# A change to a kernel

A Trainium2 kernel in raw Bass. Each change is traced through the code before it is run; then its result is given, and at the end why.

## The inputs

From the reference program:

~~~python
kernel_name = 'mk_flamingo_gated_d1_seqx_r8_b203c1'
~~~

The reference program's inputs, by name, type and shape:

~~~text
x: float32 [8, 128, 256]
ctx_2048: float32 [8, 128, 256]
g_xattn: float32 [1]
g_ffn: float32 [1]
L0_ffn_w1: float32 [1024, 256]
L0_ffn_b1: float32 [1024]
L0_ffn_w2: float32 [256, 1024]
L0_ffn_b2: float32 [256]
~~~

## The kernel

This version passes the check below.

~~~python
from contextlib import ExitStack
import concourse.bass as bass
from concourse import mybir
F32 = mybir.dt.float32
F32R = mybir.dt.float32r
BF16 = mybir.dt.bfloat16
ALU = mybir.AluOpType
ACT = mybir.ActivationFunctionType
P = 128
def flamingo_gated_block(
    nc: bass.Bass,
    x: bass.AP,
    ctx_kv: bass.AP,
    g_xattn: bass.AP,
    g_ffn: bass.AP,
    w1: bass.AP,
    b1: bass.AP,
    w2: bass.AP,
    b2: bass.AP,
    out: bass.AP,
):
    B, D, N = x.shape
    F = w1.shape[0]
    NC = N // P
    FC = F // P
    TOKENS = B * D
    PAIRS = B // 2
    GROUP = 512
    NG = TOKENS // GROUP
    BPG = GROUP // D
    HALF_W = FC // 2
    SM_SCALE = float(D) ** -0.5
    LN_EPS = 1e-5
    QUANT_EPS = 1e-8
    HALF_MEAN = 0.5 / (F * N)
    assert D == P and N == 2 * P and F % (2 * P) == 0 and TOKENS % GROUP == 0
    with ExitStack() as stack:
        def sb(name, shape, dt=F32):
            return stack.enter_context(nc.sbuf_tensor(name, shape, dt))
        def sem(name):
            return stack.enter_context(nc.semaphore(name))
        x_sb = sb("x_sb", [P, B, N])
        c_sb = sb("c_sb", [P, B, N])
        w1_sb = sb("w1_sb", [P, FC, N])
        w2_sb = sb("w2_sb", [P, NC, F])
        b1_sb = sb("b1_sb", [P, FC])
        b2_sb = sb("b2_sb", [P, N])
        gates = sb("gates", [P, 2])
        ident = sb("ident", [P, P])
        ident16 = sb("ident16", [P, P], BF16)
        ones = sb("ones", [P, P])
        neg_half = sb("neg_half", [P, B])
        stats1 = sb("stats1", [P, B, 6])
        mv1 = sb("mv1", [P, B, 2])
        var1 = sb("var1", [P, B])
        rstd1 = sb("rstd1", [P, B])
        q_sb = sb("q_sb", [P, B, N])
        ctxT = sb("ctxT", [P, B, NC, P])
        PR = 3
        probs = sb("probs", [P, PR, NC, N])
        tg = sb("tg", [P, 2])
        x1 = sb("x1", [P, B, N])
        stats2 = sb("stats2", [P, B, 6])
        mv2 = sb("mv2", [P, B, 2])
        var2 = sb("var2", [P, B])
        rstd2 = sb("rstd2", [P, B])
        z_sb = sb("z_sb", [P, B, N])
        zT_hi = sb("zT_hi", [P, NC, TOKENS], F32R)
        zT_lo = sb("zT_lo", [P, NC, TOKENS], F32R)
        w_abs = sb("w_abs", [P, F * N // P], BF16)
        row_abs = sb("row_abs", [P, 2, 2])
        thr = sb("thr", [P, 2])
        neg_thr = sb("neg_thr", [P, 2])
        below = sb("below", [P, F * N // P], BF16)
        t1 = sb("t1", [P, FC, N], BF16)
        t2 = sb("t2", [P, NC, F], BF16)
        w1T = sb("w1T", [P, NC, FC, P], F32R)
        w2T = sb("w2T", [P, FC, N], F32R)
        GR = 3
        act = sb("act", [P, GR, GROUP])
        act_hi = sb("act_hi", [P, NG, FC, GROUP], F32R)
        act_lo = sb("act_lo", [P, NG, FC, GROUP], F32R)
        b2g = sb("b2g", [P, N])
        x1b = sb("x1b", [P, B, N])
        out_sb = q_sb
        banks = [stack.enter_context(nc.psum_tensor(f"bank{i}", [P, 512], F32)) for i in range(8)]
        score_ps = [banks[0], banks[1]]
        pv_ps = [banks[2], banks[3]]
        tr_ps = [banks[4], banks[5]]
        z_ps = [banks[6], banks[7], banks[6], banks[4]]
        mean_ps = banks[7]
        wt_ps = [banks[4], banks[5], banks[5], banks[4]]
        h_ps = [banks[0], banks[1], banks[6], banks[7]]
        NH = len(h_ps)
        o_ps = [banks[2], banks[3]]
        x_loads = [(0, 1), (1, 2), (2, 4), (4, 8)]
        load_of = [next(i for i, (a, b) in enumerate(x_loads) if a <= n < b) for n in range(B)]
        x_in = [sem(f"x_in{i}") for i in range(len(x_loads))]
        c_in = [sem(f"c_in{i}") for i in range(len(x_loads))]
        w1_in, w2_in = sem("w1_in"), sem("w2_in")
        g1_in, g2_in, b1_in, b2_in = sem("g1_in"), sem("g2_in"), sem("b1_in"), sem("b2_in")
        ident_zero, ident_one, ident_ready, const_ready = (
            sem("ident_zero"), sem("ident_one"), sem("ident_ready"), sem("const_ready"))
        stats1_done, mv1_done, var1_done, rstd1_done, q_done = (
            sem("stats1_done"), sem("mv1_done"), sem("var1_done"), sem("rstd1_done"), sem("q_done"))
        ctx_tr, ctxT_done = sem("ctx_tr"), sem("ctxT_done")
        scores_done, probs_done, pv_done = sem("scores_done"), sem("probs_done"), sem("pv_done")
        tg_done, x1_done = sem("tg_done"), sem("x1_done")
        stats2_done, mv2_done, var2_done, rstd2_done, z_done = (
            sem("stats2_done"), sem("mv2_done"), sem("var2_done"), sem("rstd2_done"), sem("z_done"))
        z_tr, zhi_done, zlo_done = sem("z_tr"), sem("zhi_done"), sem("zlo_done")
        abs_done, mean_done, thr_done = sem("abs_done"), sem("mean_done"), sem("thr_done")
        below_done, below2_done, tern_done = sem("below_done"), sem("below2_done"), sem("tern_done")
        h_free, hi2_done = sem("h_free"), sem("hi2_done")
        w_tr, wT_done = sem("w_tr"), sem("wT_done")
        h_done, act_done, hi_done, lo_done = sem("h_done"), sem("act_done"), sem("hi_done"), sem("lo_done")
        b2g_done, x1b_done, o_done, out_done, stored = (
            sem("b2g_done"), sem("x1b_done"), sem("o_done"), sem("out_done"), sem("stored"))
        x_dram = x.rearrange("b d n -> d b n")
        c_dram = ctx_kv.rearrange("b d n -> d b n")
        out_dram = out.rearrange("b d n -> d b n")
        w1_dram = w1.rearrange("(p j) n -> p j n", j=FC)
        b1_dram = b1.rearrange("(p j) -> p j", j=FC)
        w2_dram = w2.rearrange("(c p) f -> p c f", p=P)
        WCOLS = F * N // P
        BELOW_PART = WCOLS // 8
        w1_flat = w1_sb[:, :, :].rearrange("p j n -> p (j n)")
        w2_flat = w2_sb[:, :, :].rearrange("p c f -> p (c f)")
        t1_flat = t1[:, :, :].rearrange("p j n -> p (j n)")
        t2_flat = t2[:, :, :].rearrange("p c f -> p (c f)")
        HI_ON_VECTOR = [u for u in range(FC) if u % 2 == 0]
        hi_count = [sum(v not in HI_ON_VECTOR for v in range(u + 1)) for u in range(NG * FC)]
        block = stack.enter_context(nc.Block())
        @block.sync
        def _(sp):
            def load_batches(i):
                a, b = x_loads[i]
                sp.dma_start(x_sb[:, a:b, :], x_dram[:, a:b, :]).then_inc(x_in[i], 16)
                sp.dma_start(c_sb[:, a:b, :], c_dram[:, a:b, :]).then_inc(c_in[i], 16)
            load_batches(0)
            load_batches(1)
            load_batches(2)
            sp.dma_start(w1_sb[:, :, :], w1_dram).then_inc(w1_in, 16)
            load_batches(3)
            sp.dma_start(w2_sb[:, :, :], w2_dram).then_inc(w2_in, 16)
            sp.dma_start(b1_sb[:, :], b1_dram).then_inc(b1_in, 16)
            sp.dma_start(b2_sb[:, :], b2.partition_broadcast(P)).then_inc(b2_in, 16)
            for b in range(B):
                sp.wait_ge(out_done, b + 1)
                sp.dma_start(out_dram[:, b, :], out_sb[:, b, :]).then_inc(stored, 16)
            sp.wait_ge(stored, 16 * B)
        @block.gpsimd
        def _(pool):
            nc.gpsimd.memset(ident[:, :], 0.0).then_inc(ident_zero, 1)
            nc.gpsimd.memset(neg_half[:, :], -0.5).then_inc(const_ready, 1)
            pool.wait_ge(ident_zero, 1)
            nc.gpsimd.affine_select(out=ident[:, :], in_=ident[:, :], compare_op=ALU.not_equal, fill=1.0,
                                    base=0, pattern=[[-1, P]], channel_multiplier=1).then_inc(ident_one, 1)
            pool.dma_start(gates[:, 0:1], g_xattn.partition_broadcast(P)).then_inc(g1_in, 16)
            pool.dma_start(gates[:, 1:2], g_ffn.partition_broadcast(P)).then_inc(g2_in, 16)
            def rstd(mv, var, r, mv_sem, var_sem, r_sem, a, b):
                pool.wait_ge(mv_sem, b)
                nc.gpsimd.tensor_scalar(var[:, a:b], mv[:, a:b, 1], LN_EPS, None, ALU.add).then_inc(var_sem, b - a)
                pool.wait_ge(var_sem, b)
                pool.wait_ge(const_ready, 1)
                nc.gpsimd.tensor_tensor(r[:, a:b], var[:, a:b], neg_half[:, a:b], ALU.pow).then_inc(r_sem, b - a)
            def below2(h):
                pool.wait_ge(thr_done, 4)
                if h == 0:
                    pool.wait_ge(tern_done, 2)
                part = slice(h * BELOW_PART, (h + 1) * BELOW_PART)
                nc.gpsimd.tensor_scalar(below[:, part], w2_flat[:, part], neg_thr[:, 1:2], None,
                                        ALU.is_lt).then_inc(below2_done, 1)
            for a, b in ((0, 1), (1, 2), (2, 4), (4, 6), (6, 8)):
                rstd(mv1, var1, rstd1, mv1_done, var1_done, rstd1_done, a, b)
            for b in range(B):
                rstd(mv2, var2, rstd2, mv2_done, var2_done, rstd2_done, b, b + 1)
                if b >= B - 2:
                    below2(b - B + 2)
            for h in range(2, WCOLS // BELOW_PART):
                below2(h)
            pool.wait_ge(b2_in, 16)
            pool.wait_ge(tg_done, 1)
            nc.gpsimd.tensor_scalar(b2g[:, :], b2_sb[:, :], tg[:, 1:2], 1.0, ALU.mult, ALU.mult).then_inc(b2g_done, 1)
            pool.wait_ge(b2g_done, 1)
            for b in range(B):
                pool.wait_ge(x1_done, b + 1)
                nc.gpsimd.tensor_tensor(x1b[:, b, :], x1[:, b, :], b2g[:, :], ALU.add).then_inc(x1b_done, 1)
        @block.scalar
        def _(act_e):
            nc.scalar.preload_act_table(ACT.Sigmoid)
            def ctxT_copy(b):
                act_e.wait_ge(ctx_tr, b + 1)
                nc.scalar.activation(ctxT[:, b, :, :], tr_ps[b % 2][:, 0:N].rearrange("p (c v) -> p c v", c=NC),
                                     ACT.Copy).then_inc(ctxT_done, 1)
            def sigmoid(b):
                act_e.wait_ge(scores_done, b + 1)
                if b >= PR:
                    act_e.wait_ge(pv_done, b - PR + 1)
                nc.scalar.activation(probs[:, b % PR, :, :], score_ps[b % 2][:, :].rearrange("p (c m) -> p c m", c=NC),
                                     ACT.Sigmoid, scale=SM_SCALE).then_inc(probs_done, 1)
            def z_hi(k):
                act_e.wait_ge(z_tr, k + 1)
                nc.scalar.activation(
                    zT_hi[:, :, 2 * k * P:(2 * k + 2) * P].rearrange("p c (b t) -> p b c t", b=2),
                    z_ps[k][:, :].rearrange("p (b c t) -> p b c t", b=2, c=NC), ACT.Copy).then_inc(zhi_done, 1)
            def abs_sum(w, i, h, w_sem):
                act_e.wait_ge(w_sem, 16)
                if 2 * i + h:
                    act_e.wait_ge(abs_done, 2 * i + h)
                part = slice(h * WCOLS // 2, (h + 1) * WCOLS // 2)
                nc.scalar.activation(w_abs[:, part], w[:, part], ACT.Abs,
                                     accum_out=row_abs[:, i, h:h + 1]).then_inc(abs_done, 1)
            def wT_copy(dst, i):
                act_e.wait_ge(w_tr, i + 1)
                nc.scalar.activation(dst, wt_ps[i][:, :].bitcast(BF16), ACT.Copy).then_inc(wT_done, 1)
            def gelu(u):
                g, j = divmod(u, FC)
                act_e.wait_ge(h_done, u + 1)
                if u == 0:
                    act_e.wait_ge(b1_in, 16)
                if u >= GR:
                    act_e.wait_ge(lo_done, u - GR + 1)
                first = nc.scalar.activation(act[:, u % GR, :], h_ps[u % NH][:, :], ACT.Gelu, bias=b1_sb[:, j:j + 1])
                first.then_inc(act_done, 1)
                if u not in HI_ON_VECTOR:
                    nc.scalar.activation(act_hi[:, g, j, :], h_ps[u % NH][:, :], ACT.Gelu,
                                         bias=b1_sb[:, j:j + 1]).then_inc(hi_done, 1)
            for s in range(B + 4):
                if s < B:
                    ctxT_copy(s)
                    sigmoid(s)
                if s == 0:
                    act_e.wait_ge(g1_in, 16)
                    act_e.wait_ge(g2_in, 16)
                    nc.scalar.activation(tg[:, :], gates[:, :], ACT.Tanh).then_inc(tg_done, 1)
                if s in (3, 4):
                    abs_sum(w1_flat, 0, s - 3, w1_in)
                if s in (6, 7):
                    abs_sum(w2_flat, 1, s - 6, w2_in)
                if s in (5, 7, 9):
                    z_hi((s - 5) // 2)
                if s == 8:
                    for c in range(NC):
                        wT_copy(w1T[:, c, :, :].rearrange("p j f -> p (j f)"), c)
            for u in range(NG * FC):
                gelu(u)
                if u == 1:
                    z_hi(3)
                if u == FC - 1:
                    for h in range(2):
                        wT_copy(w2T[:, h * HALF_W:(h + 1) * HALF_W, :].rearrange("p j d -> p (j d)"), 2 + h)
        @block.vector
        def _(dve):
            nc.vector.memset(ones[:, :], 1.0).then_inc(const_ready, 1)
            dve.wait_ge(ident_one, 1)
            nc.vector.tensor_copy(ident16[:, :], ident[:, :]).then_inc(ident_ready, 1)
            def ln_stats(src, stats, mv, s_sem, mv_sem, b):
                nc.vector.bn_stats(stats[:, b, :], src[:, b, :]).then_inc(s_sem, 1)
                dve.wait_ge(s_sem, b + 1)
                nc.vector.bn_aggr(mv[:, b, :], stats[:, b, :]).then_inc(mv_sem, 1)
            def stats_x(b):
                dve.wait_ge(x_in[load_of[b]], 16)
                ln_stats(x_sb, stats1, mv1, stats1_done, mv1_done, b)
            def normed(dst, src, mv, r, r_sem, d_sem, b):
                dve.wait_ge(r_sem, b + 1)
                nc.vector.tensor_scalar(dst[:, b, :], src[:, b, :], mv[:, b, 0:1], r[:, b:b + 1],
                                        ALU.subtract, ALU.mult).then_inc(d_sem, 1)
            def q_of(b):
                normed(q_sb, x_sb, mv1, rstd1, rstd1_done, q_done, b)
            def residual1(b):
                dve.wait_ge(pv_done, b + 1)
                dve.wait_ge(tg_done, 1)
                nc.vector.scalar_tensor_tensor(out=x1[:, b, :], in0=pv_ps[b % 2][:, 0:N], scalar=tg[:, 0:1],
                                               in1=x_sb[:, b, :], op0=ALU.mult, op1=ALU.add).then_inc(x1_done, 1)
                dve.wait_ge(x1_done, b + 1)
                ln_stats(x1, stats2, mv2, stats2_done, mv2_done, b)
            def z_of(b):
                normed(z_sb, x1, mv2, rstd2, rstd2_done, z_done, b)
            def z_lo(k):
                dve.wait_ge(zhi_done, k + 1)
                tokens = slice(2 * k * P, (2 * k + 2) * P)
                nc.vector.tensor_tensor(
                    zT_lo[:, :, tokens].rearrange("p c (b t) -> p b c t", b=2),
                    z_ps[k][:, :].rearrange("p (b c t) -> p b c t", b=2, c=NC),
                    zT_hi[:, :, tokens].bitcast(F32).rearrange("p c (b t) -> p b c t", b=2),
                    ALU.subtract).then_inc(zlo_done, 1)
            def threshold(i):
                dve.wait_ge(mean_done, i + 1)
                nc.vector.tensor_scalar(thr[:, i:i + 1], mean_ps[:, 0:1], HALF_MEAN, 0.5 * QUANT_EPS,
                                        ALU.mult, ALU.max).then_inc(thr_done, 1)
                nc.vector.tensor_scalar(neg_thr[:, i:i + 1], mean_ps[:, 0:1], -HALF_MEAN, -0.5 * QUANT_EPS,
                                        ALU.mult, ALU.min).then_inc(thr_done, 1)
            def ternary1(h):
                part = slice(h * WCOLS // 2, (h + 1) * WCOLS // 2)
                dve.wait_ge(thr_done, 2)
                nc.vector.tensor_scalar(below[:, part], w1_flat[:, part], neg_thr[:, 0:1], None,
                                        ALU.is_lt).then_inc(below_done, 1)
                dve.wait_ge(below_done, h + 1)
                nc.vector.scalar_tensor_tensor(out=t1_flat[:, part], in0=w1_flat[:, part], scalar=thr[:, 0:1],
                                               in1=below[:, part], op0=ALU.is_gt,
                                               op1=ALU.subtract).then_inc(tern_done, 1)
            def ternary2(h):
                part = slice(h * WCOLS // 2, (h + 1) * WCOLS // 2)
                dve.wait_ge(thr_done, 4)
                dve.wait_ge(below2_done, (h + 1) * WCOLS // 2 // BELOW_PART)
                nc.vector.scalar_tensor_tensor(out=t2_flat[:, part], in0=w2_flat[:, part], scalar=thr[:, 1:2],
                                               in1=below[:, part], op0=ALU.is_gt,
                                               op1=ALU.subtract).then_inc(tern_done, 1)
            def act_rest(u):
                g, j = divmod(u, FC)
                dve.wait_ge(act_done, u + 1)
                if u in HI_ON_VECTOR:
                    nc.vector.tensor_copy(act_hi[:, g, j, :], act[:, u % GR, :]).then_inc(hi2_done, 1)
                    dve.wait_ge(hi2_done, HI_ON_VECTOR.index(u) + 1)
                else:
                    dve.wait_ge(hi_done, hi_count[u])
                nc.vector.tensor_tensor(act_lo[:, g, j, :], act[:, u % GR, :], act_hi[:, g, j, :].bitcast(F32),
                                        ALU.subtract).then_inc(lo_done, 1)
            def residual2(b):
                dve.wait_ge(o_done, b + 1)
                dve.wait_ge(x1b_done, b + 1)
                nc.vector.scalar_tensor_tensor(out=out_sb[:, b, :], in0=o_ps[b % 2][:, 0:N], scalar=tg[:, 1:2],
                                               in1=x1b[:, b, :], op0=ALU.mult, op1=ALU.add).then_inc(out_done, 1)
            stats_x(0)
            stats_x(1)
            q_of(0)
            stats_x(2)
            stats_x(3)
            q_of(1)
            for s in range(B + 4):
                if s + 2 < B:
                    q_of(s + 2)
                if s < B - 4:
                    stats_x(s + 4)
                if 2 <= s < B + 2:
                    residual1(s - 2)
                if 3 <= s < B + 3:
                    z_of(s - 3)
                if s == 5:
                    threshold(0)
                    ternary1(0)
                    z_lo(0)
                if s == 6:
                    ternary1(1)
                if s == 7:
                    z_lo(1)
                if s == 8:
                    threshold(1)
                if s == 9:
                    z_lo(2)
            for u in range(NG * FC):
                act_rest(u)
                if u == 1:
                    z_lo(3)
                if u in (2, 4):
                    ternary2((u - 2) // 2)
                if u == FC + 3:
                    residual2(0)
                if u == FC + 5:
                    residual2(1)
            for b in range(2, B):
                residual2(b)
        @block.tensor
        def _(pe):
            def ctx_transposes(b):
                pe.wait_ge(c_in[load_of[b]], 16)
                if b >= 2:
                    pe.wait_ge(ctxT_done, b - 1)
                for c in range(NC):
                    mm = nc.tensor.transpose(tr_ps[b % 2][:, c * P:(c + 1) * P], c_sb[:, b, c * P:(c + 1) * P],
                                             ident[:, :])
                mm.then_inc(ctx_tr, 1)
            def scores(b):
                pe.wait_ge(q_done, b + 1)
                if b >= 2:
                    pe.wait_ge(probs_done, b - 1)
                for c in range(NC):
                    mm = nc.tensor.matmul(score_ps[b % 2][:, c * N:(c + 1) * N], q_sb[:, b, c * P:(c + 1) * P],
                                          c_sb[:, b, :], start=True, stop=True)
                mm.then_inc(scores_done, 1)
            def pv(b):
                pe.wait_ge(ctxT_done, b + 1)
                pe.wait_ge(probs_done, b + 1)
                if b >= 2:
                    pe.wait_ge(x1_done, b - 1)
                for c in range(NC):
                    mm = nc.tensor.matmul(pv_ps[b % 2][:, 0:N], ctxT[:, b, c, :], probs[:, b % PR, c, :],
                                          start=(c == 0), stop=(c == NC - 1))
                mm.then_inc(pv_done, 1)
            def z_transposes(k):
                pe.wait_ge(z_done, 2 * k + 2)
                if k == 1:
                    pe.wait_ge(thr_done, 2)
                if k == 2:
                    pe.wait_ge(zlo_done, 1)
                if k == 3:
                    pe.wait_ge(wT_done, 1)
                for b in range(2):
                    for c in range(NC):
                        mm = nc.tensor.transpose(z_ps[k][:, (2 * b + c) * P:(2 * b + c + 1) * P],
                                                 z_sb[:, 2 * k + b, c * P:(c + 1) * P], ident[:, :])
                mm.then_inc(z_tr, 1)
            def mean(i):
                pe.wait_ge(abs_done, 2 * i + 2)
                pe.wait_ge(const_ready, 2)
                if i == 1:
                    pe.wait_ge(zlo_done, 2)
                for h in range(2):
                    mm = nc.tensor.matmul(mean_ps[:, 0:1], ones[:, :], row_abs[:, i, h:h + 1], start=(h == 0),
                                          stop=(h == 1))
                mm.then_inc(mean_done, 1)
            def w1_transposes():
                pe.wait_ge(tern_done, 2)
                pe.wait_ge(ctxT_done, B)
                for c in range(NC):
                    for j in range(FC):
                        mm = nc.tensor.transpose(wt_ps[c][:, :].bitcast(BF16)[:, j * P:(j + 1) * P],
                                                 t1[:, j, c * P:(c + 1) * P], ident16[:, :])
                    mm.then_inc(w_tr, 1)
            def w2_transposes(h):
                pe.wait_ge(tern_done, 4)
                pe.wait_ge(wT_done, 2)
                if h == 1:
                    pe.wait_ge(zlo_done, 4)
                by_slot = t2[:, :, :].rearrange("p c (f j) -> p c j f", j=FC)
                for j in range(HALF_W):
                    for c in range(NC):
                        mm = nc.tensor.transpose(
                            wt_ps[2 + h][:, :].bitcast(BF16)[:, (j * NC + c) * P:(j * NC + c + 1) * P],
                            by_slot[:, c, h * HALF_W + j, :], ident16[:, :])
                mm.then_inc(w_tr, 1)
            def up(u):
                g, j = divmod(u, FC)
                if j == 0:
                    pe.wait_ge(zlo_done, (g + 1) * BPG // 2)
                if u == 0:
                    pe.wait_ge(wT_done, 2)
                if u >= NH:
                    pe.wait_ge(act_done, u - NH + 1)
                    if u - NH not in HI_ON_VECTOR:
                        pe.wait_ge(hi_done, hi_count[u - NH])
                elif u < 2:
                    pe.wait_ge(probs_done, B)
                elif u == 2:
                    pe.wait_ge(zlo_done, 3)
                else:
                    pe.wait_ge(thr_done, 4)
                tokens = slice(g * GROUP, (g + 1) * GROUP)
                for c in range(NC):
                    for k, part in enumerate((zT_hi, zT_lo)):
                        mm = nc.tensor.matmul(h_ps[u % NH][:, :], w1T[:, c, j, :], part[:, c, tokens],
                                              start=(c == 0 and k == 0), stop=(c == NC - 1 and k == 1))
                mm.then_inc(h_done, 1)
            def down(b):
                g, t = divmod(b, BPG)
                pe.wait_ge(lo_done, (g + 1) * FC)
                if b == 0:
                    pe.wait_ge(wT_done, 4)
                    pe.wait_ge(x1_done, B)
                if b >= 2:
                    pe.wait_ge(out_done, b - 1)
                tokens = slice(t * D, (t + 1) * D)
                for j in range(FC):
                    for k, part in enumerate((act_hi, act_lo)):
                        mm = nc.tensor.matmul(o_ps[b % 2][:, 0:N], part[:, g, j, tokens], w2T[:, j, :],
                                              start=(j == 0 and k == 0), stop=(j == FC - 1 and k == 1))
                mm.then_inc(o_done, 1)
            pe.wait_ge(ident_one, 1)
            for s in range(B + 2):
                if s < B:
                    ctx_transposes(s)
                    scores(s)
                if s >= 2:
                    pv(s - 2)
                if s == 5:
                    mean(0)
                if s == 7:
                    pass
                if s == 8:
                    mean(1)
                    pe.wait_ge(ident_ready, 1)
                    w1_transposes()
                if s in (5, 7, 9):
                    z_transposes((s - 5) // 2)
            for u in range(FC):
                up(u)
                if u == 1:
                    z_transposes(3)
            for h in range(2):
                w2_transposes(h)
            up(FC)
            up(FC + 1)
            down(0)
            up(FC + 2)
            up(FC + 3)
            down(1)
            for u in range(FC + 4, 2 * FC):
                up(u)
            for b in range(2, B):
                down(b)
_INS = ["x", "ctx_2048", "g_xattn", "g_ffn", "L0_ffn_w1", "L0_ffn_b1", "L0_ffn_w2", "L0_ffn_b2"]
def kernel(**inputs):
    import numpy as np
    import concourse.bacc as bacc
    from concourse.bass_utils import run_bass_kernel_spmd
    nc = bacc.Bacc("TRN2", target_bir_lowering=False, num_devices=1)
    arrays, args = {}, []
    for name in _INS:
        a = np.ascontiguousarray(inputs[name])
        arrays[f"in_{name}"] = a
        args.append(nc.dram_tensor(f"in_{name}", a.shape, mybir.dt.from_np(a.dtype), kind="ExternalInput").ap())
    shape = inputs["x"].shape
    args.append(nc.dram_tensor("out_x", shape, F32, kind="ExternalOutput").ap())
    flamingo_gated_block(nc, *args)
    r = run_bass_kernel_spmd(nc, [arrays], core_ids=[0])
    return r.results[0]["out_x"]
~~~

## The check

Each version is built for the chip and then run in the instruction-level simulator with its race detector on. The run must end, and the outputs must be finite and agree with the reference within bounds. A version can fail by a data race, a semaphore race, a deadlock, NaN or inf, wrong values, a read of memory that it has not written, or a refusal by the build. The simulator fills memory that was never written with NaN and refuses most reads of bytes that still belong to an earlier tile.

## Change 1, to the kernel above

~~~diff
--- before.py
+++ after.py
@@ -88,7 +88,7 @@
         pv_ps = [banks[2], banks[3]]
         tr_ps = [banks[4], banks[5]]
         z_ps = [banks[6], banks[7], banks[6], banks[4]]
-        mean_ps = banks[7]
+        mean_ps = [banks[7], banks[6]]
         wt_ps = [banks[4], banks[5], banks[5], banks[4]]
         h_ps = [banks[0], banks[1], banks[6], banks[7]]
         NH = len(h_ps)
@@ -140,8 +140,8 @@
             load_batches(0)
             load_batches(1)
             load_batches(2)
+            load_batches(3)
             sp.dma_start(w1_sb[:, :, :], w1_dram).then_inc(w1_in, 16)
-            load_batches(3)
             sp.dma_start(w2_sb[:, :, :], w2_dram).then_inc(w2_in, 16)
             sp.dma_start(b1_sb[:, :], b1_dram).then_inc(b1_in, 16)
             sp.dma_start(b2_sb[:, :], b2.partition_broadcast(P)).then_inc(b2_in, 16)
@@ -171,7 +171,7 @@
                 part = slice(h * BELOW_PART, (h + 1) * BELOW_PART)
                 nc.gpsimd.tensor_scalar(below[:, part], w2_flat[:, part], neg_thr[:, 1:2], None,
                                         ALU.is_lt).then_inc(below2_done, 1)
-            for a, b in ((0, 1), (1, 2), (2, 4), (4, 6), (6, 8)):
+            for a, b in ((0, 1), (1, 2), (2, 4), (4, 8)):
                 rstd(mv1, var1, rstd1, mv1_done, var1_done, rstd1_done, a, b)
             for b in range(B):
                 rstd(mv2, var2, rstd2, mv2_done, var2_done, rstd2_done, b, b + 1)
@@ -236,10 +236,12 @@
                     nc.scalar.activation(tg[:, :], gates[:, :], ACT.Tanh).then_inc(tg_done, 1)
                 if s in (3, 4):
                     abs_sum(w1_flat, 0, s - 3, w1_in)
-                if s in (6, 7):
-                    abs_sum(w2_flat, 1, s - 6, w2_in)
+                if s in (5, 6):
+                    abs_sum(w2_flat, 1, s - 5, w2_in)
                 if s in (5, 7, 9):
                     z_hi((s - 5) // 2)
+                if s == B - 1:
+                    nc.scalar.preload_act_table(ACT.Gelu)
                 if s == 8:
                     for c in range(NC):
                         wT_copy(w1T[:, c, :, :].rearrange("p j f -> p (j f)"), c)
@@ -247,7 +249,7 @@
                 gelu(u)
                 if u == 1:
                     z_hi(3)
-                if u == FC - 1:
+                if u == FC + 1:
                     for h in range(2):
                         wT_copy(w2T[:, h * HALF_W:(h + 1) * HALF_W, :].rearrange("p j d -> p (j d)"), 2 + h)
         @block.vector
@@ -255,8 +257,10 @@
             nc.vector.memset(ones[:, :], 1.0).then_inc(const_ready, 1)
             dve.wait_ge(ident_one, 1)
             nc.vector.tensor_copy(ident16[:, :], ident[:, :]).then_inc(ident_ready, 1)
-            def ln_stats(src, stats, mv, s_sem, mv_sem, b):
+            def ln_stats(src, stats, mv, s_sem, mv_sem, b, between=None):
                 nc.vector.bn_stats(stats[:, b, :], src[:, b, :]).then_inc(s_sem, 1)
+                if between:
+                    between()
                 dve.wait_ge(s_sem, b + 1)
                 nc.vector.bn_aggr(mv[:, b, :], stats[:, b, :]).then_inc(mv_sem, 1)
             def stats_x(b):
@@ -268,13 +272,15 @@
                                         ALU.subtract, ALU.mult).then_inc(d_sem, 1)
             def q_of(b):
                 normed(q_sb, x_sb, mv1, rstd1, rstd1_done, q_done, b)
-            def residual1(b):
+            def residual1(b, between):
                 dve.wait_ge(pv_done, b + 1)
                 dve.wait_ge(tg_done, 1)
                 nc.vector.scalar_tensor_tensor(out=x1[:, b, :], in0=pv_ps[b % 2][:, 0:N], scalar=tg[:, 0:1],
                                                in1=x_sb[:, b, :], op0=ALU.mult, op1=ALU.add).then_inc(x1_done, 1)
+                if b >= 1:
+                    z_of(b - 1)
                 dve.wait_ge(x1_done, b + 1)
-                ln_stats(x1, stats2, mv2, stats2_done, mv2_done, b)
+                ln_stats(x1, stats2, mv2, stats2_done, mv2_done, b, between)
             def z_of(b):
                 normed(z_sb, x1, mv2, rstd2, rstd2_done, z_done, b)
             def z_lo(k):
@@ -287,15 +293,17 @@
                     ALU.subtract).then_inc(zlo_done, 1)
             def threshold(i):
                 dve.wait_ge(mean_done, i + 1)
-                nc.vector.tensor_scalar(thr[:, i:i + 1], mean_ps[:, 0:1], HALF_MEAN, 0.5 * QUANT_EPS,
+                nc.vector.tensor_scalar(thr[:, i:i + 1], mean_ps[i][:, 0:1], HALF_MEAN, 0.5 * QUANT_EPS,
                                         ALU.mult, ALU.max).then_inc(thr_done, 1)
-                nc.vector.tensor_scalar(neg_thr[:, i:i + 1], mean_ps[:, 0:1], -HALF_MEAN, -0.5 * QUANT_EPS,
+                nc.vector.tensor_scalar(neg_thr[:, i:i + 1], mean_ps[i][:, 0:1], -HALF_MEAN, -0.5 * QUANT_EPS,
                                         ALU.mult, ALU.min).then_inc(thr_done, 1)
-            def ternary1(h):
+            def below1(h):
                 part = slice(h * WCOLS // 2, (h + 1) * WCOLS // 2)
                 dve.wait_ge(thr_done, 2)
                 nc.vector.tensor_scalar(below[:, part], w1_flat[:, part], neg_thr[:, 0:1], None,
                                         ALU.is_lt).then_inc(below_done, 1)
+            def ternary1(h):
+                part = slice(h * WCOLS // 2, (h + 1) * WCOLS // 2)
                 dve.wait_ge(below_done, h + 1)
                 nc.vector.scalar_tensor_tensor(out=t1_flat[:, part], in0=w1_flat[:, part], scalar=thr[:, 0:1],
                                                in1=below[:, part], op0=ALU.is_gt,
@@ -326,35 +334,40 @@
             stats_x(1)
             q_of(0)
             stats_x(2)
+            q_of(1)
             stats_x(3)
-            q_of(1)
-            for s in range(B + 4):
-                if s + 2 < B:
-                    q_of(s + 2)
-                if s < B - 4:
-                    stats_x(s + 4)
-                if 2 <= s < B + 2:
-                    residual1(s - 2)
-                if 3 <= s < B + 3:
-                    z_of(s - 3)
-                if s == 5:
+            stats_x(4)
+            q_of(2)
+            q_of(3)
+            for b in range(5, B):
+                stats_x(b)
+            for b in range(4, B):
+                q_of(b)
+            def extra(b):
+                if b == 3:
                     threshold(0)
+                    below1(0)
+                if b == 4:
                     ternary1(0)
+                    below1(1)
+                if b == 5:
                     z_lo(0)
-                if s == 6:
+                if b == 6:
+                    threshold(1)
+                if b == 7:
+                    z_lo(1)
+            for b in range(B):
+                residual1(b, (lambda: extra(b)) if b >= 3 else None)
+                if b == 5:
                     ternary1(1)
-                if s == 7:
-                    z_lo(1)
-                if s == 8:
-                    threshold(1)
-                if s == 9:
-                    z_lo(2)
+            z_lo(2)
+            z_of(B - 1)
             for u in range(NG * FC):
                 act_rest(u)
                 if u == 1:
                     z_lo(3)
-                if u in (2, 4):
-                    ternary2((u - 2) // 2)
+                if u in (4, 7):
+                    ternary2((u - 4) // 3)
                 if u == FC + 3:
                     residual2(0)
                 if u == FC + 5:
@@ -393,7 +406,7 @@
                 if k == 1:
                     pe.wait_ge(thr_done, 2)
                 if k == 2:
-                    pe.wait_ge(zlo_done, 1)
+                    pe.wait_ge(thr_done, 4)
                 if k == 3:
                     pe.wait_ge(wT_done, 1)
                 for b in range(2):
@@ -405,9 +418,9 @@
                 pe.wait_ge(abs_done, 2 * i + 2)
                 pe.wait_ge(const_ready, 2)
                 if i == 1:
-                    pe.wait_ge(zlo_done, 2)
+                    pe.wait_ge(zlo_done, 1)
                 for h in range(2):
-                    mm = nc.tensor.matmul(mean_ps[:, 0:1], ones[:, :], row_abs[:, i, h:h + 1], start=(h == 0),
+                    mm = nc.tensor.matmul(mean_ps[i][:, 0:1], ones[:, :], row_abs[:, i, h:h + 1], start=(h == 0),
                                           stop=(h == 1))
                 mm.then_inc(mean_done, 1)
             def w1_transposes():
@@ -445,7 +458,7 @@
                 elif u == 2:
                     pe.wait_ge(zlo_done, 3)
                 else:
-                    pe.wait_ge(thr_done, 4)
+                    pe.wait_ge(zlo_done, 2)
                 tokens = slice(g * GROUP, (g + 1) * GROUP)
                 for c in range(NC):
                     for k, part in enumerate((zT_hi, zT_lo)):
@@ -467,30 +480,32 @@
                                               start=(j == 0 and k == 0), stop=(j == FC - 1 and k == 1))
                 mm.then_inc(o_done, 1)
             pe.wait_ge(ident_one, 1)
-            for s in range(B + 2):
-                if s < B:
-                    ctx_transposes(s)
-                    scores(s)
+            for s in range(B):
+                ctx_transposes(s)
+                scores(s)
                 if s >= 2:
                     pv(s - 2)
-                if s == 5:
+                if s == 4:
                     mean(0)
-                if s == 7:
+                if s in (5, 7):
+                    z_transposes((s - 5) // 2)
+                if s == 6:
                     pass
-                if s == 8:
-                    mean(1)
-                    pe.wait_ge(ident_ready, 1)
-                    w1_transposes()
-                if s in (5, 7, 9):
-                    z_transposes((s - 5) // 2)
-            for u in range(FC):
+            pv(B - 2)
+            pe.wait_ge(ident_ready, 1)
+            w1_transposes()
+            mean(1)
+            pv(B - 1)
+            up(0)
+            up(1)
+            z_transposes(2)
+            up(2)
+            up(3)
+            z_transposes(3)
+            for u in range(4, FC + 2):
                 up(u)
-                if u == 1:
-                    z_transposes(3)
             for h in range(2):
                 w2_transposes(h)
-            up(FC)
-            up(FC + 1)
             down(0)
             up(FC + 2)
             up(FC + 3)
~~~

### Trace

1. The diff in order.
- `mean_ps`: now a list, bank 7 for i=0 and bank 6 for i=1.
- SP: `load_batches(3)` moves ahead of the w1 load.
- Pool: the last two `rstd` groups become (4,8).
- ACT: w2 `abs_sum` at s=5,6; `preload_act_table(ACT.Gelu)` at s=7; w2T copies after gelu(FC+1).
- DVE: `between` hook in `ln_stats`; `z_of(b-1)` inside `residual1(b)`; `ternary1` split into `below1` and `ternary1`; indexed `mean_ps[i]`; all q work first; new residual loop; `ternary2` at u=4,7.
- PE waits: z_transposes(2) on `thr_done` 4, mean(1) on `zlo_done` 1, up(3) on `zlo_done` 2.
- PE order: mean(0) at s=4, z_transposes at s=5,7, then pv(6), w1_transposes, mean(1), pv(7), up 0 and 1, z2, up 2 and 3, z3, up 4..FC+1, w2_transposes, down(0).

2. Sizes. `x_loads` gives B=8; D=128, so TOKENS=1024, NG=2, BPG=4. A bf16 view of one bank has 1024 columns, which FC·128 fills at FC=8. WCOLS is 2048 and BELOW_PART is 256. No tensor grows.

3. Early DVE order: can the regrouped rstd1 starve a q? Order: stats 0,1, q0, stats 2, q1, stats 3,4, q2, q3, stats 5,6,7, q4..7. q1 needs pool group (1,2), which waits `mv1_done` 2. q2 and q3 need group (2,4), which waits 4, supplied by stats 0..3. q4 needs group (4,8), which waits 8, and all eight stats precede it. `var_sem` gains b-a=4 and reaches 8. These depend only on loads, so no cycle arises. The x and c load of batches 4..7 keeps its own semaphore per load, so the SP reorder mixes no counts.

4. Does `residual1` cycle with pool? In residual1(b), `z_of(b-1)` waits `rstd2_done` b. Pool's rstd(b-1) waits `mv2_done` b, whose bn_aggr(b-1) ended residual1(b-1). For b=1 this is mv2_done 1; for b=7, rstd(6) waits 7 and is issued before `below2(0)`. z_of(7), after the loop, needs rstd(7), which follows below2(0). That one waits `thr_done` 4 and `tern_done` 2, both produced before residual1(7). The new x1 is read by bn_stats only after `wait_ge(x1_done, b + 1)`; z_of reads the older slice, covered through rstd2. The hook runs between bn_stats and the wait on its semaphore, so bn_aggr still waits. No loop forms.

5. PE, s=4..7, against DVE and ACT.
- s=4: pv(2), then mean(0) waits `abs_done` 2. ACT s=4 needs ctx_tr and scores of batch 4, both issued earlier in PE's s=4.
- s=5: pv(3), then z_transposes(0) waits z_done 2, from z_of(1) in residual1(2), needing pv(2). ACT's z_hi(0) waits for it after abs_sum; PE does not need a later ACT item to get there.
- DVE residual1(3) calls threshold(0), which needs mean_done 1, already issued at s=4.
- s=7: pv(5), then z_transposes(1) waits z_done 4 (z_of(3) in residual1(4), needing pv(4) at s=6) and thr_done 2.
- ACT sigmoid(7) waits pv_done 5, which is pv(4). All are satisfiable.

6. The PE tail: is there a cycle through mean(1)? residual1(5) uses pv(5), then z_lo(0) with zhi_done 1, then ternary1(1), giving tern_done 2. PE does pv(6), w1_transposes (tern_done 2, ctxT_done 8), then mean(1) (abs_done 4 from ACT s=6, zlo_done 1). residual1(6) needs nothing on PE later than pv(6) before threshold(1), which takes mean_done 2. pv(7) needs x1_done 6. residual1(7) then runs z_lo(1), with zhi_done 2 from ACT s=7. up(0) needs zlo_done 2 and wT_done 2 (ACT s=8). z_transposes(2) needs z_done 6, from residual1(6), and thr_done 4. ACT s=9 z_hi(2) and DVE z_lo(2) follow; up(2) takes zlo_done 3. z_transposes(3) needs z_done 8 from z_of(7), issued directly after z_lo(2). The chain completes.

7. Are the banks 6 and 7 reuses ordered?
- Bank 7: mean(0) is its first user; z_transposes(1) waits thr_done 2, after both threshold reads. up(3) waits zlo_done 2, after z_lo(1), which itself waited z_hi(1).
- Bank 6: z_transposes(0); mean(1) waits zlo_done 1, so both the ACT and DVE reads have ended. z_transposes(2) waits thr_done 4, so threshold(1)'s two reads have ended. up(2) waits zlo_done 3.
The Trainium skill's PSUM page asks for guarding by bank × quadrant; each engine change here has a completion semaphore. mean's start flag clears has_written bits across the bank, yet the transposes there do not accumulate and no group is open.

8. Banks 4 and 5. w1_transposes waits ctxT_done 8, clearing ctx reads. z_transposes(3) overwrites bank 4 after wT_done 1. w2_transposes(0) uses bank 5 after wT_done 2; half 1 uses bank 4 after zlo_done 4. Ordered.

9. Does delaying the w2T copies block down(0)? PE issues up(9) before w2_transposes. Those wait tern_done 4: ternary2 after act_rest(4) and act_rest(7), needing nothing on PE later than up(7). ACT runs gelu(8) and gelu(9), which need lo_done 6 and 7, then copies on w_tr 3 and 4, giving wT_done 4. down(0) also needs lo_done 8 from act_rest(7). up(8) needs zlo_done 4 from z_lo(3), after act_rest(1); z_hi(3) follows gelu(1) and z_transposes(3) precedes up(4). up(9) waits act_done 6 and hi_done for u=5. residual2(0), after act_rest(11), has up(11) and down(0) already issued. No wait is circular.

10. `below`, thresholds, w_abs. below1(1) is issued before ternary1(1), which waits below_done 2; ternary1(0) waits 1. thr[:,0] is covered by below1's thr_done 2 wait. Pool overwrites `below` only after tern_done 2 in below2(0), and later parts follow on that queue. ternary2(0) needs below2_done 4, ternary2(1) 8. abs_sum still waits abs_done before reusing w_abs.

11. Can the Gelu preload spoil Abs, Copy or Sigmoid? The last sigmoid and Abs precede it. Only Copy runs between it and gelu(0), and the Trainium skill's ScalarE page says cheap functions such as copy are in every set. Values are untouched.

12. Counters keep their meaning: z_lo issues 0,1,2,3, z_of 0..7, tern_done w1 before w2, z_hi 0..3. All `mean_ps` uses are indexed, and `residual1` is always called with its second argument. New operands are the old kinds in the same memories.

13. No fault was found. The riskiest new access is mean(1) in bank 6 between two z tiles; it is closed by `pe.wait_ge(zlo_done, 1)` before it and `pe.wait_ge(thr_done, 4)` in z_transposes(2). The riskiest wait is threshold(1) inside residual1(6), closed because mean(1) is issued before pv(7). A pass is forecast.

Verdict before the run: it passes the check (chance of passing: 90 in 100).

### Result

The version passed the check.

## Why change 1 passed

A near version deadlocked:

~~~text
DeadlockException: Deadlock detected!
simulate(): machine quiescent with 7 timeline(s) still parked — deadlock:
  Core 0: PE waits for ACT, ACT waits for PE.
  Core 0: PE is stuck at I-599 (EventSemaphore, just before kernel.py:421): abs_done (Sem138) is 1 and must be >= 2. ACT I-225 (Activation, kernel.py:212) would add 1, but comes 4 instructions after I-219, where ACT is stuck; 2 more instructions would add to it.
  Core 0: ACT is stuck at I-219 (Activation, kernel.py:194): ctx_tr (Sem123) is 5 and must be >= 6. PE I-605 (Matmult, kernel.py:382) would add 1, but comes 5 instructions after I-599, where PE is stuck; 2 more instructions would add to it.
[cut]
~~~

From that version to this one:

~~~diff
--- before.py
+++ after.py
@@ -235,6 +235,8 @@
                     act_e.wait_ge(g2_in, 16)
                     nc.scalar.activation(tg[:, :], gates[:, :], ACT.Tanh).then_inc(tg_done, 1)
-                if s in (4, 5, 6, 7):
-                    abs_sum(*((w1_flat, 0, s - 4, w1_in) if s < 6 else (w2_flat, 1, s - 6, w2_in)))
+                if s in (3, 4):
+                    abs_sum(w1_flat, 0, s - 3, w1_in)
+                if s in (5, 6):
+                    abs_sum(w2_flat, 1, s - 5, w2_in)
                 if s in (5, 7, 9):
                     z_hi((s - 5) // 2)
@@ -493,6 +495,6 @@
             pe.wait_ge(ident_ready, 1)
             w1_transposes()
+            mean(1)
             pv(B - 1)
-            mean(1)
             up(0)
             up(1)
~~~

The place that could break most easily is `mean(0)`, now at `if s == 4:` on PE. It waits `abs_done` for `2 * i + 2` = 2, and everything PE issues later, including batch 5's context transposes, stands behind it. ACT must therefore reach both w1 `abs_sum` calls without needing batch 5. The line that ensures it is `if s in (3, 4):` with `abs_sum(w1_flat, 0, s - 3, w1_in)`. The second half sum follows `ctxT_copy(4)` and `sigmoid(4)`, which need `ctx_tr` 5, `scores_done` 5 and `pv_done` 2. PE issues all of those before `mean(0)`.

The near version put the w1 sums at s=4 and 5. The second then stood after `ctxT_copy(5)`, which needs `ctx_tr` 6. The message matches: PE waits for `abs_done` at 1 to reach 2, and ACT waits for `ctx_tr` at 5 to reach 6, with each missing increment behind the other's stall. The rule comes from the code and the message: a queue stopped at a wait cannot reach its later increments.

Swapping `mean(1)` and `pv(B - 1)` is not needed to escape this cycle: `pv(B - 1)` needs `x1_done` 6, which `residual1(5)` supplies. The w2 sums' move from s=6 and 7 to s=5 and 6 does not touch it either, as they stand after the second w1 sum. Neither was run apart from the move of the w1 sums.

The trace in hindsight. The forecast was right. Step 5 decided it: "ACT s=4 needs ctx_tr and scores of batch 4, both issued earlier in PE's s=4", which is the dependency the near version lost. It leaves out that `sigmoid(4)` also waits `pv_done` 2, met by pv(1) at PE s=3. Step 13 ranks the bank 6 reuse as the riskiest access and `threshold(1)` as the riskiest wait, whereas the near run points to `mean(0)`'s place. Its reason for that wait, that `mean(1)` is issued before pv(7), is a true order but not what closes it: pv(7) needs nothing after `residual1(5)` on DVE, so the opposite order would close no cycle. No other trace step is at fault. The pass settles, for the simulator, the waits of steps 6 and 9 and the bank orders of steps 7 and 8. It does not settle the chip.

To carry over. When a wait moves earlier on one engine's queue, check that the increments it needs stand, on the other engine's queue, before any instruction that waits for something the first engine issues only after that wait.
